# A change to a kernel

A Trainium2 kernel in raw Bass. Each change is traced through the code before it is run; then its result is given, and at the end why.

## The inputs

From the reference program:

~~~python
kernel_name = 'mk_adaln_d1_jaxref_r8_2b9e6b'
~~~

The reference program's inputs, by name, type and shape:

~~~text
L0_attn_x: float32 [16, 512, 128]
L0_attn_ln_g: float32 [128]
L0_attn_ln_b: float32 [128]
L0_attn_Wq: float32 [128, 1024]
L0_attn_Wk: float32 [128, 1024]
L0_attn_Wv: float32 [128, 1024]
L0_attn_Wo: float32 [1024, 128]
L0_ffn_w_gate: float32 [352, 128]
L0_ffn_w_up: float32 [352, 128]
L0_ffn_w_down: float32 [128, 352]
L0_c: float32 [16, 128]
L0_wmod: float32 [128, 768]
~~~

## The kernel

This version passes the check below. Parts that the changes do not touch are left out, as marked.

~~~python
from contextlib import ExitStack
import numpy as np
import concourse.bass as bass
from concourse import mybir
F32 = mybir.dt.float32
I32 = mybir.dt.int32
ALU = mybir.AluOpType
ACT = mybir.ActivationFunctionType
AX_X = mybir.AxisListType.X
P = 128
B = 16
NC = 4
D = 128
# ... lines 14 to 18 left out
SA, CA, GA, SB, CB, GB = range(NMOD)
LN_EPS = 1e-5
RIDGE_EPS = 1e-4
DECAY = 0.9
SCALE = 0.125
FI = 352
QB = 16
NBF = D // QB
NBI = FI // QB
MIDS = (0.25, 0.75, 1.25, 1.75, 2.5, 3.5, 5.0)
STEPS = (0.5, 0.5, 0.5, 0.5, 1.0, 1.0, 2.0)
FI_CHUNKS = [(0, 128), (128, 128), (256, FI - 256)]
GB_N = 4
G = B // GB_N
T = GB_N * NC
# ... lines 34 to 41 stand in the diff
    def inc(self, ins):
        ins.then_inc(self.sem, 1)
        self.n += 1
        return self.n
    def wait(self, n=None):
        self.eng.wait_ge(self.sem, self.base + (self.n if n is None else n))
    def link(self, ins):
        self.inc(ins)
        self.wait()
def make_identity(nc, pool, ident, sem, count, value=1.0, offset=0):
    nc.gpsimd.memset(ident, 0.0).then_inc(sem, 1)
    pool.wait_ge(sem, count + 1)
    nc.gpsimd.affine_select(out=ident, in_=ident, compare_op=ALU.not_equal, fill=value, base=-offset,
                            pattern=[[-1, ident.shape[1]]], channel_multiplier=1).then_inc(sem, 1)
def bcast(ap, dim, n):
    a = ap.unsqueeze(dim)
    shape = list(a.shape)
    shape[dim] = n
    return a.to_broadcast(shape)
def token_stats(nc, ch, x, raw, mv, done):
    for t in range(NC):
        ch.inc(nc.vector.bn_stats(raw[:, t], x[:, t]))
    wait_apart(ch.eng, ch.sem, ch.base + ch.n)
    for t in range(NC):
        last = nc.vector.bn_aggr(mv[:, t], raw[:, t:t + 1])
    last.then_inc(done, 1)
def rsqrt_on_pool(nc, pool, rstd, var, nhalf, sem, n):
    nc.gpsimd.tensor_scalar(rstd, var, LN_EPS, None, ALU.add).then_inc(sem, 1)
    pool.wait_ge(sem, n + 1)
    return nc.gpsimd.tensor_tensor(rstd, rstd, nhalf, ALU.pow)
def front_pass(nc, x, ln_g, ln_b, c, wmod, s_mod, s_c, s_xnt, s_base):
    with ExitStack() as ctx:
        sb = lambda name, shape, dt=F32: ctx.enter_context(nc.sbuf_tensor("f_" + name, shape, dt))
        ps = lambda name, shape: ctx.enter_context(nc.psum_tensor("f_" + name, shape, F32))
        sem = lambda name: ctx.enter_context(nc.semaphore("f_" + name))
        ident = sb("ident", [P, P])
        c_sb, c_act, c_t = sb("c", [B, D]), sb("c_act", [B, D]), sb("c_t", [P, B])
        wmod_sb = sb("wmod", [P, NMOD, D])
        mod, mabs, msgn = sb("mod", [B, NMOD, D]), sb("mabs", [B, D]), sb("msgn", [B, D])
        lng, lnb = sb("lng", [P, D]), sb("lnb", [P, D])
        nhalf = sb("nhalf", [P, NC])
        two = lambda name, shape: [sb(f"{name}{s}", shape) for s in range(2)]
        xs, hs, ns = (two(n, [P, GB_N, NC, D]) for n in ("x", "h", "xn"))
        xt, cm, bs = (two(n, [P, GB_N, NC, D]) for n in ("xt", "cm", "base"))
        md = two("md", [P, GB_N, 3, D])
        raw = sb("raw", [P, GB_N, NC, 6])
        mv, rstd, nm = two("mv", [P, GB_N, NC, 2]), two("rstd", [P, GB_N, NC]), two("nm", [P, GB_N, NC])
        p_t = [ps(f"pt{i}", [P, NC, D]) for i in range(2)]
        p_c = [ps(f"pc{i}", [P, NC, D]) for i in range(2)]
        p_m, p_ct = ps("pm", [B, 2, BANK]), ps("pct", [P, B])
        ident_ok, const_in = sem("ident_ok"), sem("const_in")
        c_silu, c_turned, c_t_ok, mod_mm, mod_raw = (sem(n) for n in ("c_silu", "c_turned", "c_t_ok", "mod_mm", "mod_raw"))
        mod_ready, mod_out = sem("mod_ready"), sem("mod_out")
        x_in = [sem(f"x_in{s}") for s in range(2)]
        saved = [sem(f"saved{s}") for s in range(2)]
        stat_ok, rstd_ok, nm_ok, hat_ok = (sem(n) for n in ("stat_ok", "rstd_ok", "nm_ok", "hat_ok"))
        pool_chain, dve_chain = sem("pool_chain"), sem("dve_chain")
        xn_ok, base_ok, mm_ok, evac_ok = (sem(n) for n in ("xn_ok", "base_ok", "mm_ok", "evac_ok"))
        LOADS, STORES = 16 * 2 * GB_N, 16 * 3 * GB_N
        AHEAD, EVAC_AHEAD = 2 * GB_N, 2
        CONSTS = 16 * 4
        with nc.Block() as block:
            @block.sync
            def _(sp):
                sp.dma_start(c_sb[:], c).then_inc(const_in, 16)
                sp.dma_start(wmod_sb[:], wmod.rearrange("k (m d) -> k m d", m=NMOD)).then_inc(const_in, 16)
                sp.dma_start(lng[:], ln_g.partition_broadcast(P)).then_inc(const_in, 16)
                sp.dma_start(lnb[:], ln_b.partition_broadcast(P)).then_inc(const_in, 16)
                sp.wait_ge(mod_ready, 1)
                sp.dma_start(s_mod, mod[:]).then_inc(mod_out, 16)
                sp.wait_ge(mod_out, 16)
                def load(g, s):
                    for bb in range(GB_N):
                        b = g * GB_N + bb
                        sp.wait_ge(base_ok, b + 1)
                        sp.dma_start(xs[s][:, bb], x[b].rearrange("(c p) d -> p c d", p=P)).then_inc(x_in[s], 16)
                        sp.dma_start(md[s][:, bb], s_mod[b, 0:3, :].partition_broadcast(P)).then_inc(x_in[s], 16)
                def store(g, s):
                    for bb in range(GB_N):
                        b = g * GB_N + bb
                        sp.wait_ge(evac_ok, b + 1 + EVAC_AHEAD)
                        sp.dma_start(s_xnt[b], xt[s][:, bb]).then_inc(saved[s], 16)
                        sp.dma_start(s_c[b], cm[s][:, bb]).then_inc(saved[s], 16)
                        sp.wait_ge(base_ok, b + 1 + AHEAD)
                        sp.dma_start(s_base[b], bs[s][:, bb]).then_inc(saved[s], 16)
# ... lines 127 to 129 left out
                    for s in range(2):
                        store(gg * 2 + s, s)
                        load(gg * 2 + (s + 2), s)
                for s in range(2):
                    store(G - 2 + s, s)
                for s in range(2):
                    sp.wait_ge(saved[s], STORES * (G // 2 + 1))
            @block.gpsimd
            def _(pool):
                make_identity(nc, pool, ident[:], ident_ok, 0)
                nc.gpsimd.memset(nhalf[:], -0.5).then_inc(pool_chain, 1)
                pool.wait_ge(pool_chain, 1)
                with pool.Fori(0, G) as g:
                    for k in range(2):
                        for bb in range(GB_N):
                            n = g * (2 * GB_N) + (k * GB_N + bb)
                            wait_apart(pool, stat_ok, n + 1)
                            rsqrt_on_pool(nc, pool, rstd[k][:, bb], mv[k][:, bb, :, 1], nhalf[:], pool_chain,
                                          n + 1).then_inc(rstd_ok, 1)
            @block.scalar
            def _(act):
                act.wait_ge(const_in, CONSTS)
                nc.scalar.activation(c_act[:], c_sb[:], ACT.Silu).then_inc(c_silu, 1)
                act.wait_ge(c_turned, 1)
                nc.scalar.activation(c_t[:], p_ct[:], ACT.Copy).then_inc(c_t_ok, 1)
                act.wait_ge(mod_mm, 1)
                nc.scalar.activation(mod[:].rearrange("b (i m) d -> b i (m d)", i=2), p_m[:, :, 0:3 * D], ACT.Copy).then_inc(mod_raw, 1)
                with act.Fori(0, G // 2) as gg:
                    for s in range(2):
                        g = gg * 2 + s
                        for k, (src, dst) in enumerate(((xs[s], hs[s]), (hs[s], ns[s]))):
                            for bb in range(GB_N):
                                act.wait_ge(nm_ok, g * (2 * GB_N) + (k * GB_N + bb + 1))
# ... lines 163 to 165 left out
                                last.then_inc(hat_ok, 1)
                        act.wait_ge(saved[s], gg * STORES + STORES)
# ... lines 168 to 196 left out
            def _(dve):
                ch = Chain(dve, dve_chain)
                dve.sem_inc(base_ok, AHEAD)
                dve.sem_inc(evac_ok, EVAC_AHEAD)
                for s in range(2):
                    dve.sem_inc(saved[s], STORES)
# ... lines 203 to 206 left out
                    ch.link(nc.vector.tensor_scalar(msgn[:], mod[:, m], 0.0, 2.0, ALU.is_ge, ALU.mult))
                    ch.link(nc.vector.tensor_scalar(msgn[:], msgn[:], -1.0, None, ALU.add))
                    ch.link(nc.vector.tensor_tensor(mod[:, m], msgn[:], mabs[:], ALU.mult))
                ch.inc(nc.vector.tensor_scalar(mod[:, CA], mod[:, CA], 1.0, None, ALU.add))
                nc.vector.tensor_scalar(mod[:, CB], mod[:, CB], 1.0, None, ALU.add).then_inc(mod_ready, 1)
                first = ch.n
                per_group = GB_N * (2 * NC + 2 + 2)
                with dve.Fori(0, G // 2) as gg:
                    for s in range(2):
                        g = gg * 2 + s
                        if s == 0:
                            ch.base = gg * (2 * per_group)
                            ch.n = first
                        x_, h_, n_, m_ = xs[s], hs[s], ns[s], md[s]
                        dve.wait_ge(x_in[s], gg * LOADS + LOADS)
                        for bb in range(GB_N):
                            token_stats(nc, ch, x_[:, bb], raw[:, bb], mv[0][:, bb], stat_ok)
                        for k in range(2):
                            for bb in range(GB_N):
                                dve.wait_ge(rstd_ok, g * (2 * GB_N) + (k * GB_N + bb + 1))
                                nc.vector.scalar_tensor_tensor(nm[k][:, bb], mv[k][:, bb, :, 0], -1.0, rstd[k][:, bb],
                                                               ALU.mult, ALU.mult).then_inc(nm_ok, 1)
                            for bb in range(GB_N):
                                dve.wait_ge(hat_ok, g * (2 * GB_N) + (k * GB_N + bb + 1))
                                if k == 0:
                                    ch.link(nc.vector.tensor_tensor(h_[:, bb], h_[:, bb], bcast(m_[:, bb, CA], 1, NC), ALU.mult))
                                    ch.link(nc.vector.tensor_tensor(h_[:, bb], h_[:, bb], bcast(m_[:, bb, SA], 1, NC), ALU.add))
                                    token_stats(nc, ch, h_[:, bb], raw[:, bb], mv[1][:, bb], stat_ok)
                                else:
                                    ch.link(nc.vector.tensor_tensor(n_[:, bb], n_[:, bb], bcast(lng[:], 1, NC), ALU.mult))
                                    nc.vector.tensor_tensor(n_[:, bb], n_[:, bb], bcast(lnb[:], 1, NC), ALU.add).then_inc(xn_ok, 1)
                                    if bb == 0:
                                        dve.wait_ge(saved[s], gg * STORES + STORES)
                                    ch.link(nc.vector.tensor_tensor(bs[s][:, bb], h_[:, bb], bcast(m_[:, bb, GA], 1, NC), ALU.mult))
                                    nc.vector.tensor_tensor(bs[s][:, bb], bs[s][:, bb], x_[:, bb], ALU.add).then_inc(base_ok, 1)
                    made = ch.n - first
                assert made == 2 * (GB_N * (2 * NC + 2 + 2)), made
def fp4_blocks(nc, ch, v, amax, scale, inv, step):
    nb = v.shape[1]
    ch.link(nc.vector.tensor_reduce(amax, v, op=ALU.max, axis=AX_X, apply_absolute_value=True))
    ch.link(nc.vector.tensor_scalar(scale, amax, 1.0 / 6.0, 1e-12, ALU.mult, ALU.max))
    ch.link(nc.vector.reciprocal(inv, scale))
    ch.link(nc.vector.tensor_tensor(v, v, bcast(inv, 2, QB), ALU.mult))
    ch.link(nc.vector.tensor_scalar(step.bitcast(I32), v.bitcast(I32), 0x7F800000, None, ALU.bitwise_and))
# ... lines 251 to 259 left out
    ch.link(nc.vector.tensor_reduce(amax, v3, op=ALU.max, axis=AX_X, apply_absolute_value=True))
# ... lines 261 to 276 left out
def ffn_pass(nc, w_gate, w_up, w_down, s_mod, s_x1, out):
    with ExitStack() as ctx:
        sb = lambda name, shape, dt=F32: ctx.enter_context(nc.sbuf_tensor("m_" + name, shape, dt))
        ps = lambda name, shape: ctx.enter_context(nc.psum_tensor("m_" + name, shape, F32))
        sem = lambda name: ctx.enter_context(nc.semaphore("m_" + name))
        NW = len(FI_CHUNKS)
# ... lines 283 to 289 left out
        S = 4
        xs = [sb(f"x{s}", [P, NC, D]) for s in range(S)]
# ... lines 292 to 294 left out
        sg = [sb(f"sg{s}", [P, NC, FI]) for s in range(2)]
        hh = [sb(f"hh{s}", [P, NC, FI]) for s in range(2)]
        hht = [sb(f"hht{s}", [P, NW, NC, P]) for s in range(2)]
        ys = [sb(f"y{s}", [P, NC, D]) for s in range(2)]
        raw = sb("raw", [P, S, NC, 6])
        mv, rstd, nm = sb("mv", [P, S, NC, 2]), sb("rstd", [P, S, NC]), sb("nm", [P, S, NC])
        amax, scale, inv = (sb(n, [P, NC * NBI]) for n in ("amax", "scale", "inv"))
        step = sb("step", [P, NC * FI])
        p_ht = ps("pht", [P, NC, D])
        p_g = [ps(f"pg{i}", [P, BANK]) for i in range(2)]
        p_u = [ps(f"pu{i}", [P, BANK]) for i in range(2)]
        p_hht = [ps(f"phht{i}", [P, NC, P]) for i in range(2)]
        p_y = ps("py", [P, NC, D])
        ident_ok, w_dma, w_q, w_turned, w_ok = (sem(n) for n in ("ident_ok", "w_dma", "w_q", "w_turned", "w_ok"))
        x_in = [sem(f"x_in{s}") for s in range(S)]
        saved = [sem(f"saved{s}") for s in range(2)]
        stat_ok, rstd_ok, nm_ok, hat_ok, pool_chain, dve_chain = (
            sem(n) for n in ("stat_ok", "rstd_ok", "nm_ok", "hat_ok", "pool_chain", "dve_chain"))
        hq_ok, ht_mm, ht_ok, gate_mm, silu_ok, hh_ok, hhq_ok, hht_mm, hht_ok, y_mm, y_ok = (
            sem(n) for n in ("hq_ok", "ht_mm", "ht_ok", "gate_mm", "silu_ok", "hh_ok", "hhq_ok", "hht_mm", "hht_ok", "y_mm", "y_ok"))
        NWEIGHTS = 2 * NW + 1
        with nc.Block() as block:
            @block.sync
            def _(sp):
                for i, w in enumerate((w_gate, w_up)):
                    for k, (at, n) in enumerate(FI_CHUNKS):
                        sp.dma_start(w_in[NW * i + k][0:n, :], w[at:at + n, :]).then_inc(w_dma, 16)
                sp.dma_start(w_in[2 * NW][:], w_down).then_inc(w_dma, 16)
                def load(b, s):
                    sp.wait_ge(y_ok, b + 1)
                    sp.dma_start(xs[s][:], s_x1[b]).then_inc(x_in[s], 16)
                    sp.dma_start(md[s][:], s_mod[b, 3:6, :].partition_broadcast(P)).then_inc(x_in[s], 16)
                def store(b, s):
                    sp.wait_ge(y_ok, b + 1 + S)
                    sp.dma_start(out[b].rearrange("(c p) d -> p c d", p=P), ys[s % 2][:]).then_inc(saved[s % 2], 16)
                for s in range(S):
                    load(s, s)
                with sp.Fori(0, B // S - 1) as bg:
                    for s in range(S):
                        store(bg * S + s, s)
                        load(bg * S + (s + S), s)
                for s in range(S):
                    store(B - S + s, s)
                for s in range(2):
                    sp.wait_ge(saved[s], 16 * (B // 2 + 1))
            @block.gpsimd
            def _(pool):
                make_identity(nc, pool, ident[:], ident_ok, 0)
                nc.gpsimd.memset(nhalf[:], -0.5).then_inc(pool_chain, 1)
                pool.wait_ge(pool_chain, 1)
                with pool.Fori(0, B // S) as bg:
                    for s in range(S):
                        b = bg * S + s
                        wait_apart(pool, stat_ok, b + 1)
                        rsqrt_on_pool(nc, pool, rstd[:, s], mv[:, s, :, 1], nhalf[:], pool_chain, b + 1).then_inc(rstd_ok, 1)
            @block.scalar
            def _(act):
                for i in range(2 * NW):
                    at, n = FI_CHUNKS[i % NW]
                    act.wait_ge(w_turned, i + 1)
                    nc.scalar.activation(w_gu[:, i // NW, at:at + n], p_g[i % 2][:, 0:n], ACT.Copy).then_inc(w_ok, 1)
                for k, (at, n) in enumerate(FI_CHUNKS):
                    act.wait_ge(w_turned, 2 * NW + k + 1)
                    nc.scalar.activation(w_dn[0:n, k], p_g[k % 2][0:n, 0:D], ACT.Copy).then_inc(w_ok, 1)
                def normalise(b, s):
                    act.wait_ge(nm_ok, b + 1)
                    for t in range(NC):
                        last = nc.scalar.activation(hs[s][:, t], xs[s][:, t], ACT.Identity,
                                                    bias=nm[:, s, t:t + 1], scale=rstd[:, s, t:t + 1])
                    last.then_inc(hat_ok, 1)
                with act.Fori(0, B // S) as bg:
                    for s in range(S):
                        normalise(bg * S + s, s)
                    for s in range(S):
# ... lines 369 to 374 left out
                        for k, (at, n) in enumerate(FI_CHUNKS):
# ... lines 376 to 378 left out
            def _(pe):
# ... lines 380 to 387 left out
                for k, (at, n) in enumerate(FI_CHUNKS):
                    pe.wait_ge(w_ok, 2 * NW + k - 1)
                    nc.tensor.transpose(p_g[k % 2][0:n, 0:D], w_in[2 * NW][:, at:at + n], ident[:]).then_inc(w_turned, 1)
# ... lines 391 to 401 left out
                def down(b, s):
                    pe.wait_ge(hhq_ok, b + 1)
                    for k, (at, n) in enumerate(FI_CHUNKS):
                        pe.wait_ge(hht_ok, b * NW + (k + 1))
                        for t in range(NC):
                            last = nc.tensor.transpose(p_hht[(NW * s + k) % 2][0:n, t], hh[s % 2][:, t, at:at + n], ident[:])
# ... lines 408 to 410 left out
                    for t in range(NC):
                        for k, (at, n) in enumerate(FI_CHUNKS):
# ... lines 413 to 419 left out
            def _(dve):
                ch = Chain(dve, dve_chain)
                dve.sem_inc(y_ok, S)
                dve.sem_inc(hh_ok, 2)
                dve.sem_inc(hht_ok, 2)
                for s in range(2):
                    dve.sem_inc(saved[s], 16)
# ... lines 427 to 432 left out
                def finish(b, s):
                    dve.wait_ge(y_mm, b + 1)
                    dve.wait_ge(saved[s % 2], ((b - s) + (s - s % 2)) * 8 + 16)
                    ch.link(nc.vector.tensor_tensor(ys[s % 2][:], p_y[:], bcast(md[s][:, 2], 1, NC), ALU.mult))
                    nc.vector.tensor_tensor(ys[s % 2][:], ys[s % 2][:], xs[s][:], ALU.add).then_inc(y_ok, 1)
                def modulate(b, s):
                    dve.wait_ge(hat_ok, b + 1)
                    ch.link(nc.vector.tensor_tensor(hs[s][:], hs[s][:], bcast(md[s][:, 1], 1, NC), ALU.mult))
                    ch.link(nc.vector.tensor_tensor(hs[s][:], hs[s][:], bcast(md[s][:, 0], 1, NC), ALU.add))
                    n = NC * NBF
                    fp4_blocks(nc, ch, hs[s][:].rearrange("p t (b k) -> p (t b) k", k=QB), amax[:, 0:n], scale[:, 0:n], inv[:, 0:n],
                               step[:, 0:n * QB].rearrange("p (b k) -> p b k", k=QB)).then_inc(hq_ok, 1)
                def combine(b, s):
                    for t in range(NC):
                        dve.wait_ge(silu_ok, b * NC + (t + 1))
                        last = nc.vector.tensor_tensor(hh[s % 2][:, t], sg[s % 2][:, t], p_u[t % 2][:, 0:FI], ALU.mult)
                        last.then_inc(hh_ok, 1)
                    dve.wait_ge(hh_ok, b * NC + (NC + 2))
                    n = NC * NBI
                    fp4_blocks(nc, ch, hh[s % 2][:].rearrange("p t (b k) -> p (t b) k", k=QB), amax[:, 0:n], scale[:, 0:n], inv[:, 0:n],
                               step[:, 0:n * QB].rearrange("p (b k) -> p b k", k=QB)).then_inc(hhq_ok, 1)
                with dve.Fori(0, B // S) as bg:
                    ch.base, ch.n = bg * per_loop, first
                    for s in range(S):
                        dve.wait_ge(x_in[s], bg * 32 + 32)
                        token_stats(nc, ch, xs[s], raw[:, s], mv[:, s], stat_ok)
                    for s in range(S):
                        b = bg * S + s
                        dve.wait_ge(rstd_ok, b + 1)
                        nc.vector.scalar_tensor_tensor(nm[:, s], mv[:, s, :, 0], -1.0, rstd[:, s], ALU.mult, ALU.mult).then_inc(nm_ok, 1)
                    modulate(bg * S, 0)
                    for s in range(S):
                        if s + 1 < S:
                            modulate(bg * S + (s + 1), s + 1)
                        if s >= 1:
                            finish(bg * S + (s - 1), s - 1)
                        combine(bg * S + s, s)
                    finish(bg * S + (S - 1), S - 1)
                    made = ch.n - first
                assert made == S * (NC + 2 + 8 + 8 + 1), made
NQ = T * HP
RING = 7
class Units:
    def __init__(self, eng, banks, filled, emptied):
        self.eng, self.banks, self.filled, self.emptied = eng, banks, filled, emptied
        self.n, self.base = 0, 0
    def fill(self, k=1, apart=False):
        at = [self.banks[(self.n + i) % RING] for i in range(k)]
        self.n += k
        if not (isinstance(self.base, int) and self.n <= RING):
            if apart:
                wait_apart(self.eng, self.emptied, self.base + (self.n - RING))
            else:
                self.eng.wait_ge(self.emptied, self.base + (self.n - RING))
        return at if k > 1 else at[0]
    def empty(self):
        bank = self.banks[self.n % RING]
        self.n += 1
        self.eng.wait_ge(self.filled, self.base + self.n)
# ... lines 492 to 499 stand in the diff
        sem = lambda name: ctx.enter_context(nc.semaphore("a_" + name))
        ident, decay, top, shift = (sb(n, [P, P]) for n in ("ident", "decay", "top", "shift"))
        wk, wv = sb("wk", [P, H, DH]), sb("wv", [P, H, DH])
        wkt, wvt, wqt = (sb(n, [P, HP, P]) for n in ("wkt", "wvt", "wqt"))
        wo = sb("wo", [P, HP, D])
        gram = sb("gram", [P, NQ, DH])
        work = sb("work", [P, NQ, DH])
        pair = sb("pair", [P, NQ, DH])
        ck = [pair[:, 32 * i:32 * i + 32, :].rearrange("p (t h) c -> p t (h c)", t=2) for i in range(2)]
        blocks = sb("blocks", [P, 2, 2, HB, HB])
        piv = sb("piv", [P, 2])
        scaled = sb("scaled", [P, 2, HB])
        out_t, out_b = sb("out_t", [P, 2, QB, HB]), sb("out_b", [P, 2, QB, QB])
# ... lines 513 to 518 left out
        wvec = sb("wvec", [P, 2, DH])
        prod = out_t[:].rearrange("p s a b -> p (s a b)")
        xnt = [sb(f"xnt{i}", [P, NC, D]) for i in range(2)]
        base_in = [sb(f"base_in{i}", [P, NC, D]) for i in range(2)]
        ga = [sb(f"ga{i}", [P, 1, D]) for i in range(2)]
        y_sb = sb("y_sb", [P, NC, D])
        banks = [ctx.enter_context(nc.psum_tensor(f"a_bank{i}", [P, BANK], F32)) for i in range(RING)]
        ident_ok, w_in, consts_ok = sem("ident_ok"), sem("w_in"), sem("consts_ok")
        filled, emptied = sem("filled"), sem("emptied")
        cg_in, cg_used = [sem(f"cg_in{i}") for i in range(2)], sem("cg_used")
        cc_in, cc_used = sem("cc_in"), sem("cc_used")
        lead_in, lead_out = sem("lead_in"), sem("lead_out")
        schur_in, schur_out = sem("schur_in"), sem("schur_out")
        basis_in, basis_out = sem("basis_in"), sem("basis_out")
        tail_in = [sem(f"tail_in{i}") for i in range(2)]
        y_out, x1_ok = sem("y_out"), sem("x1_ok")
        saved = [sem(f"saved{i}") for i in range(2)]
        pool_chain, dve_chain = sem("pool_chain"), sem("dve_chain")
        def rows(s, half):
            return slice(s * DH, s * DH + DH) if half is None else slice(s * DH + half * HB, s * DH + half * HB + HB)
        ROWS_SAFE = ((0, 0), (1, 0), (0, 1), (1, 1))
        class Tensor:
            def __init__(self, pe):
                self.pe, self.u, self.at = pe, Units(pe, banks, filled, emptied), {}
            def done(self, last):
                last.then_inc(filled, 1)
            def weights(self):
                self.pe.wait_ge(w_in, 16 * 4)
                for w in (wk, wv, None):
                    for half in range(2):
                        bank = self.u.fill()
                        for i in range(4):
                            hp = 4 * half + i
                            src = xa[:, hp, :] if w is None else w[:, 2 * hp:2 * hp + 2, :].rearrange("p h d -> p (h d)")
                            last = nc.tensor.transpose(bank[:, i * P:(i + 1) * P], src, ident[:])
                        self.done(last)
            def gram_stage(self, g):
                def load_and_scale(tp):
                    bb = tp // 2
                    if tp % 2 == 0:
                        self.pe.wait_ge(cg_in[bb % 2], (g * 2 + (bb // 2 + 1)) * 16)
                    for i in range(2):
                        for half in range(2):
# ... lines 562 to 564 left out
                            self.done(last)
                    self.at["ck", tp] = self.u.mark()
                def project(tp):
                    self.u.need(self.at["ck", tp])
                    for half in range(2):
# ... lines 570 to 575 left out
                        self.done(last)
# ... lines 577 to 583 left out
                self.at["gram"] = self.u.mark()
            def cg_used(self):
                self.u.need(self.u.mark())
                self.pe.sem_inc(cg_used, 1)
            def to_problems(self, src, mark):
                self.u.need(mark)
                for jb in range(HB // 4):
                    bank = self.u.fill()
                    for i in range(4):
                        last = nc.tensor.transpose(bank[:, i * P:(i + 1) * P], src[:, :, 4 * jb + i], ident[:])
                    self.done(last)
            def from_problems(self):
                for jb in range(HB // 4):
                    bank = self.u.fill()
                    for i in range(4):
                        last = nc.tensor.transpose(bank[:, i * P:(i + 1) * P],
                                                   blocks[:, :, :, :, 4 * jb + i].rearrange("p s h r -> p (s h r)"), ident[:])
                    self.done(last)
            def lead_extract(self, g):
                self.to_problems(gram, self.at["gram"])
            def lead_return(self, g):
                self.pe.wait_ge(lead_out, g + 1)
# ... lines 606 to 612 stand in the diff
                        for i in range(16):
                            q = 32 * k + 16 * b + i
                            a_, b_ = work[rows(s, 0), q, HB:DH], gram[rows(s, 0), q, HB:DH]
                            nc.tensor.matmul(two[b][rows(s, 0), i * HB:(i + 1) * HB], a_, b_, start=True, stop=True)
                            last = nc.tensor.matmul(two[b][rows(s, 1), i * HB:(i + 1) * HB], b_, a_, start=True, stop=True)
                        if s == 1:
                            self.done(last)
                    self.at["t", k] = self.u.mark()
                def s_units(k):
                    self.u.need(self.at["t", k])
                    two = self.u.fill(2)
                    for b in range(2):
                        q = 32 * k + 16 * b
                        nc.tensor.matmul(two[b][:].rearrange("p (q c) -> p q c", c=HB), shift[:], gram[:, q:q + 16, HB:DH],
                                         start=True, stop=False, skip_group_check=True)
                    for b, s in ROWS_SAFE:
                        for i in range(16):
                            q = 32 * k + 16 * b + i
                            last = nc.tensor.matmul(two[b][rows(s, 0), i * HB:(i + 1) * HB], gram[rows(s, 0), q, HB:DH],
                                                    work[rows(s, 0), q, 0:HB], start=False, stop=True, skip_group_check=True)
                        if s == 1:
                            self.done(last)
                t_units(0)
                for k in range(NQ // 32):
                    if k + 1 < NQ // 32:
                        t_units(k + 1)
                    s_units(k)
                self.at["schur"] = self.u.mark()
                self.to_problems(work, self.at["schur"])
            def schur_return(self, g):
                self.pe.wait_ge(schur_out, g + 1)
# ... lines 644 to 650 stand in the diff
                        for i in range(16):
                            q = 32 * k + 16 * b + i
                            last = nc.tensor.matmul(two[b][rows(s, 1), i * HB:(i + 1) * HB], pair[rows(s, 1), q, HB:DH],
                                                    work[rows(s, 1), q, 0:HB], start=True, stop=True)
                        if s == 1:
                            self.done(last)
                    self.at["v", k] = self.u.mark()
                def n_units(k):
                    self.u.need(self.at["v", k // 2])
                    two = self.u.fill(2)
                    for b in range(2):
                        q = 16 * k + 8 * b
                        nc.tensor.matmul(two[b][:].rearrange("p (q c) -> p q c", c=DH)[:, :, 0:HB], top[:], pair[:, q:q + 8, HB:DH],
                                         start=True, stop=False, skip_group_check=True)
                    for b, s in ROWS_SAFE:
# ... lines 666 to 669 left out
                        if s == 1:
                            self.done(last)
# ... lines 672 to 677 left out
                self.at["inverse"] = self.u.mark()
            def moments(self, src, mark):
                if mark is not None:
                    self.u.need(mark)
                for tb in range(T // 4):
# ... lines 683 to 686 left out
                    self.done(last)
                return self.u.mark()
            def down_to_heads(self, w, src, mark):
                self.u.need(mark)
                for half in range(2):
# ... lines 692 to 696 left out
                                                    src[:, :, h * R:(h + 1) * R], start=True, stop=True)
                    self.done(last)
                return self.u.mark()
            def up_to_model(self, w, src, mark):
                self.u.need(mark)
                for k in range(2):
                    two = self.u.fill(2)
                    for b in range(2):
                        for i in range(4):
                            hp = 4 * k + i
                            last = nc.tensor.matmul(two[b][:, i * P:(i + 1) * P].rearrange("p (t r) -> p t r", r=R), w[rows(b, None), hp, :],
                                                    src[rows(b, None)].rearrange("p (t h) r -> p t h r", h=HP)[:, :, hp, :],
                                                    start=True, stop=True)
# ... lines 710 to 716 stand in the diff
                        q = 64 * b + i
                        last = nc.tensor.matmul(two[b][rows(s, None), i * R:(i + 1) * R], pair[rows(s, None), q, :],
                                                src[rows(s, None), q, :], start=True, stop=True)
                    if s == 1:
                        self.done(last)
                return self.u.mark()
            def subspace(self, g):
                self.pe.wait_ge(cc_in, (g + 1) * 16 * GB_N)
                m = self.moments(lambda t: wv[:, :, 0:R], None)
                m = self.down_to_heads(wk, xa, m)
                m = self.apply_inverse(ya, m)
                m = self.up_to_model(wvt, yb, m)
                m = self.moments(lambda t: xa[:, t], m)
                m = self.down_to_heads(wk, xb, m)
                m = self.apply_inverse(ya, m)
                self.u.need(m)
                self.turn(lambda r: yb[:, :, r])
            def turn(self, src):
                for rb in range(R // 4):
# ... lines 736 to 738 left out
                    self.done(last)
                return self.u.mark()
            def output(self, g):
# ... lines 742 to 744 left out
                self.u.need(mu)
                self.pe.sem_inc(basis_used, 1)
# ... lines 747 to 752 left out
                self.u.need(m)
                self.pe.sem_inc(cc_used, 1)
                m = self.down_to_heads(wv, xb, m)
                m = self.up_to_model(wo, yb, m)
                for buf, mark in ((xc, mp), (xa, m)):
                    self.u.need(mark)
                    for tb in range(T // 4):
# ... lines 760 to 762 left out
                        self.done(last)
                m = self.u.mark()
                for c in range(NC):
                    self.u.need(m)
# ... lines 767 to 769 left out
                                         xb[:].rearrange("p (b c) d -> p b c d", c=NC)[:, :, c - 1],
                                         start=True, stop=False, skip_group_check=True)
                    for bb in range(GB_N):
                        t = NC * bb + c
                        last = nc.tensor.matmul(bank[:, bb * P:(bb + 1) * P], xc[:, t], xa[:, t], start=(c == 0), stop=True,
                                                skip_group_check=True)
                    self.done(last)
                    m = self.u.mark()
                self.u.need(m)
                for bb in range(GB_N):
                    self.pe.wait_ge(tail_in[bb % 2], (g * 2 + (bb // 2 + 1)) * 48)
                    bank = self.u.fill()
                    for c in range(NC):
                        last = nc.tensor.matmul(bank[:, c * P:(c + 1) * P], xnt[bb % 2][:, c], xb[:, NC * bb + c], start=True, stop=True)
                    self.done(last)
        class Scalar:
            def __init__(self, act):
                self.act, self.u = act, Units(act, banks, filled, emptied)
            def move(self, out, view, scale=1.0, part=slice(0, P), last=True):
                ins = nc.scalar.activation(out, view, ACT.Copy, scale=scale)
                if last:
                    ins.then_inc(emptied, 1)
            def flag(self, sem_):
                self.act.wait_ge(emptied, self.u.base + self.u.n)
                self.act.sem_inc(sem_, 1)
            def weights(self):
                for dst in (wkt, wvt, wqt):
                    for half in range(2):
                        bank = self.u.empty()
                        self.move(dst[:, 4 * half:4 * half + 4], bank[:].rearrange("p (h m) -> p h m", m=P))
            def gram_stage(self, g):
                def ck_units(tp):
                    for i in range(2):
                        for half in range(2):
# ... lines 804 to 815 left out
            def to_problems(self, half, done):
# ... lines 817 to 820 left out
                self.flag(done)
# ... lines 822 to 934 left out
        def run(eng, e):
# ... lines 936 to 941 left out
            with eng.Fori(0, G - 1) as g:
                e.u.base = g * UNITS
                walk(e, g, False, False)
            assert e.u.n - start == UNITS and UNITS % RING == 0, e.u.n - start
            e.u.base = (G - 1) * UNITS
# ... lines 947 to 950 left out
        with nc.Block() as block:
            @block.sync
            def _(sp):
# ... lines 954 to 963 left out
                    for bb in range(GB_N):
                        sp.dma_start(cc[:, NC * bb:NC * bb + NC], s_c[g * GB_N + bb]).then_inc(cc_in, 16)
                def tail(g):
                    for bb in range(GB_N):
                        b = g * GB_N + bb
                        i = bb % 2
                        sp.wait_ge(x1_ok, b + 1)
                        sp.dma_start(xnt[i][:], s_xnt[b]).then_inc(tail_in[i], 16)
                        sp.dma_start(base_in[i][:], s_base[b]).then_inc(tail_in[i], 16)
                        sp.dma_start(ga[i][:], s_mod[b, GA:GA + 1, :].partition_broadcast(P)).then_inc(tail_in[i], 16)
                        if bb >= 1:
                            store(b - 1, 1 - i)
                    store(g * GB_N + (GB_N - 1), (GB_N - 1) % 2)
                def store(b, i):
                    sp.wait_ge(x1_ok, b + 1 + 2)
                    sp.dma_start(s_x1[b], base_in[i][:]).then_inc(saved[i], 16)
                    wait_apart(sp, saved[i], 8 * (b - i) + 16)
                load_c(0)
                load_cc(0)
                with sp.Fori(0, G - 1) as g:
                    load_c(g + 1)
                    tail(g)
                    load_cc(g + 1)
                tail(G - 1)
            @block.gpsimd
            def _(pool):
                make_identity(nc, pool, ident[:], ident_ok, 0)
                make_identity(nc, pool, decay[:], ident_ok, 2, DECAY)
                make_identity(nc, pool, top[:], ident_ok, 4)
                make_identity(nc, pool, shift[:], ident_ok, 6, offset=HB)
                pool.wait_ge(ident_ok, 8)
                nc.gpsimd.memset(top[rows(0, 1), :], 0.0).then_inc(ident_ok, 1)
                pool.wait_ge(ident_ok, 9)
                nc.gpsimd.memset(top[rows(1, 1), :], 0.0).then_inc(consts_ok, 1)
                def combine(b, i, g2):
                    pool.wait_ge(y_out, b + 1)
                    pool.wait_ge(tail_in[i], g2)
                    nc.gpsimd.tensor_tensor(y_sb[:], y_sb[:], ga[i][:].to_broadcast([P, NC, D]), ALU.mult).then_inc(pool_chain, 1)
                    pool.wait_ge(pool_chain, b + 1)
# ... lines 1003 to 1014 left out
            def _(dve):
                ch = Chain(dve, dve_chain)
                V = nc.vector
                dve.sem_inc(x1_ok, 2)
                dve.sem_inc(cg_used, 2)
                dve.sem_inc(cc_used, 1)
# ... lines 1021 to 1023 left out
                def invert(half, done):
# ... lines 1025 to 1048 left out
                    V.tensor_copy(m[:, :, h:HB, 0:h], m[:, :, 0:h, h:HB].rearrange("p s r c -> p s c r")).then_inc(done, 1)
# ... lines 1050 to 1057 left out
                def lead(g):
# ... lines 1059 to 1064 left out
                def orthogonalise(g):
# ... lines 1066 to 1085 left out
                    dve.sem_inc(basis_out, 1)
# ... lines 1087 to 1090 left out
                lead(0)
                first = ch.n
                with dve.Fori(0, G - 1) as g:
                    ch.base, ch.n = g * LINKS, first
                    schur(g)
                    lead(g + 1)
# ... lines 1097 to 1099 left out
                ch.base, ch.n = (G - 1) * LINKS, first
# ... lines 1101 to 1124 left out
~~~

## The check

Each version is built for the chip and then run in the instruction-level simulator with its race detector on. The run must end, and the outputs must be finite and agree with the reference within bounds. A version can fail by a data race, a semaphore race, a deadlock, NaN or inf, wrong values, a read of memory that it has not written, or a refusal by the build. The simulator fills memory that was never written with NaN and refuses most reads of bytes that still belong to an earlier tile. The race detector takes semaphore waits and drains, with what follows from them, as order. Queue order serves between TensorE's matmuls and transposes, except in the row-tile case below; on another engine it does not order a compute instruction's write after an earlier compute instruction's read, whatever the distance. It also counts as data races, when nothing orders them, two engines on one PSUM bank and 32-partition quadrant, reads included; two matmuls from different row tiles of one tiling mode into one bank and quadrant; and two Pool instructions in which different Q7 cores both read or both write the same 16 partitions, the cores being counted from each operand's start partition. A wait on an engine's compute instruction covers its earlier compute instructions. Most reads of SBUF or PSUM bytes last written under another tensor's name are refused, padding included.

## Change 1, to the kernel above

~~~diff
--- before.py
+++ after.py
@@ -34,8 +34,8 @@
 HB = 32
 BANK = 512
 def wait_apart(eng, sem, count):
+    eng.wait_ge(sem, 1)
     eng.wait_ge(sem, count)
-    eng.wait_ge(sem, 1)
 class Chain:
     def __init__(self, eng, sem):
         self.eng, self.sem, self.n, self.base = eng, sem, 0, 0
@@ -492,8 +492,11 @@
         return bank
     def mark(self):
         return self.n
-    def need(self, mark):
-        self.eng.wait_ge(self.emptied, self.base + mark)
+    def need(self, mark, apart=False):
+        if apart:
+            wait_apart(self.eng, self.emptied, self.base + mark)
+        else:
+            self.eng.wait_ge(self.emptied, self.base + mark)
 def attention_pass(nc, Wq, Wk, Wv, Wo, s_mod, s_c, s_xnt, s_base, s_x1):
     with ExitStack() as ctx:
         sb = lambda name, shape, dt=F32: ctx.enter_context(nc.sbuf_tensor("a_" + name, shape, dt))
@@ -606,7 +609,7 @@
                 self.from_problems()
                 self.at["lead"] = self.u.mark()
             def schur(self, g):
-                self.u.need(self.at["lead"])
+                self.u.need(self.at["lead"], apart=True)
                 def t_units(k):
                     two = self.u.fill(2, apart=True)
                     for n, (b, s) in enumerate(ROWS_SAFE):
@@ -644,7 +647,7 @@
                 self.from_problems()
                 self.at["sback"] = self.u.mark()
             def assemble(self, g):
-                self.u.need(self.at["sback"])
+                self.u.need(self.at["sback"], apart=True)
                 def v_units(k):
                     two = self.u.fill(2, apart=True)
                     for b, s in ROWS_SAFE:
@@ -710,7 +713,7 @@
                         self.done(last)
                 return self.u.mark()
             def apply_inverse(self, src, mark):
-                self.u.need(mark)
+                self.u.need(mark, apart=True)
                 two = self.u.fill(2, apart=True)
                 for b, s in ROWS_SAFE:
                     for i in range(64):
~~~

### Trace

1. Hunks in the diff's order.
   - `wait_apart`: the two waits trade places, so `wait_ge(sem, 1)` precedes `wait_ge(sem, count)`. Callers visible: `token_stats` (dve_chain), the two Pool loops (stat_ok), `Units.fill(apart=True)` (emptied), `store` in the attention pass (saved[i]).
   - `Units.need` gains `apart=False`; when true it calls `wait_apart` on `emptied` with `base + mark`.
   - `schur`, `assemble`, `apply_inverse`: `need(..., apart=True)`, adding one `wait_ge(emptied, 1)` each on TensorE. No buffer, bank, shape or increment changes.

2. Does the swap change what is known afterwards? Both forms wait for `sem >= 1` and `sem >= count`. The visible uses of these semaphores are increments and `wait_ge`; none is decremented or cleared in the printed lines. A conjunction of two thresholds on a rising counter holds at the same moment in either order, and the stronger threshold is still waited for before the consumer. The printed code emits each as its own `wait_ge` on the engine.

3. Can the leading wait for 1 block where the old order did not? It could only if count were 0 or less, and even then the old helper also waited for 1.
   - Front pass, Pool: g=0, k=0, bb=0 gives n=0, so waits 1 then 1. A middle trip g=1, k=1, bb=2 gives n=8+6=14, so 1 then 15. The last, g=3, k=1, bb=3, gives n=31, so 1 then 32. DVE increments stat_ok once per `token_stats`, 8 times per group, 32 in all over G=4.
   - FFN pass, Pool: b=0 waits 1 and 1; b=15 waits 1 and 16. DVE gives 16 increments.
   - `token_stats`: four `ch.inc` come before the wait, so count is at least 4. The increments come from earlier instructions on the same DVE queue, which need nothing later.
   No deadlock arises here.

4. The attention `store` is the most delicate: `saved[i]` is a DMA semaphore, and a DMA raises it by up to sixteen separate steps.
   - b=0, i=0: the DMA of `base_in[0]` increments by 16; the waits are 1 and then 8*0+16=16. The first may pass while bytes are in flight.
   - b=2, i=0: 8*2+16=32, with the previous 16 already awaited. b=15, i=1: 8*14+16=128, the eighth store on slot 1.
   The Trainium skill's DMA page warns that only the full 16 means the data has landed. Nothing is issued between the two waits, and the full count is the second, so no load of `base_in[i]` can slip in. This concern is closed by `eng.wait_ge(sem, count)` now standing last.

5. Is the early wait for 1 a semaphore race, met by different increments?
   - saved[i]: `store` waits for its own count before the next store on that slot, so one DMA at a time is outstanding on each semaphore. For b=0 that single DMA meets both thresholds; from b=2 the value 16 has already been observed by the same SP.
   - stat_ok and dve_chain: the printed increments come from DVE alone, in chain order.
   - emptied: the printed increment is in `Scalar.move`, on ACT. Parts of the ACT class are left out. The wait for 1 is old news on TensorE by the time of `schur`, since `gram_stage` has already run `need(self.at["ck", tp])`.

6. Could the order of waits matter to row tiles? `t_units` starts with matmuls in row tile 0 and goes on to row tile 64 through ROWS_SAFE, and queue order does not serve across row tiles of one tiling mode that write one bank and quadrant. The question is whether the count wait, now adjacent to the first matmul, still covers the matmuls with s=1.
   Take the schedule for k: t0, t1, s0, t2, s1, t3. Counting units after the lead mark L: t0 ends at L+2, t1 at L+4, s0 at L+6, t2 at L+8, s1 at L+10, t3 at L+12. t3 waits for L+5, while the last `need` (in s1) gave only L+4. So for t3 the fill wait is essential: its second bank, unit L+11, reuses the bank of the unit that brought emptied to L+5.
   If the wait held only the first matmul, the s=1 writes to partitions 64-127 of that bank could meet ACT's read of s0. The printed code, however, issues `wait_ge` on the engine, not on an instruction. The Trainium skill's VectorE page counts a wait among the instructions that the sequencer handles alone. A wait in TensorE's stream holds every later dispatch, whichever row tile follows. Folding a wait into the next matmul is not shown in any printed line, so no failure can be rested on it. Some doubt remains, since the helper's name suggests such a motive.

7. The added `need` waits. In `schur`, TensorE now issues emptied>=1, emptied>=base+lead mark, emptied>=1, emptied>=fill count. The same holds in `assemble` with the sback mark and in `apply_inverse` with the mark passed to it. All marks are unchanged and positive. The earlier fills were already passed to ACT by `self.done(last)`, so ACT can empty them without a later TensorE action. The fills and moves are not counted differently, so `e.u.n - start == UNITS` keeps its value.

8. Legality and names. `apart` is a parameter with a default, so the other calls of `need` are unaffected; `wait_apart` is defined at module level before `Units`. In `need`, `self.eng`, `self.emptied` and `self.base` all exist. `base` may be a loop expression, and `base + mark` was formed that way before. No memory is allocated and no operand changes, so no unwritten read or space limit is touched.

9. Weighing. No wait is removed, no threshold lowered and no increment moved; deadlock, wrong values and unwritten reads have no route. The riskiest place is t3's s=1 matmuls into the bank of s0, closed by `wait_apart(self.eng, self.emptied, self.base + (self.n - RING))`, whose strong wait still precedes them all in TensorE's stream. The remaining risk is a data race there if the wait were tied to one matmul alone. The forecast is that the version passes.

Verdict before the run: it passes the check (chance of passing: 70 in 100).

### Result

The version failed with a semaphore race.

~~~text
SemaphoreRace: SP (I-13257) waits for semaphore $143 a_saved0 >= 1, which can be met part-way through SP (I-1152) (incremented it to 16): on hardware the wait may pass before all of it has landed.
~~~

## Why change 1 failed

Another version passed the same check. Against the failing version (the hunks that bear on the fault; 12 others are left out):

~~~diff
--- before.py
+++ after.py
@@ -33,9 +33,9 @@
 T = GB_N * NC
 HB = 32
 BANK = 512
-def wait_apart(eng, sem, count):
-    eng.wait_ge(sem, 1)
+def wait_apart(eng, sem, count, passed):
     eng.wait_ge(sem, count)
+    eng.sem_inc(passed, 1)
 class Chain:
     def __init__(self, eng, sem):
         self.eng, self.sem, self.n, self.base = eng, sem, 0, 0
@@ -980,7 +980,7 @@
                 def store(b, i):
                     sp.wait_ge(x1_ok, b + 1 + 2)
                     sp.dma_start(s_x1[b], base_in[i][:]).then_inc(saved[i], 16)
-                    wait_apart(sp, saved[i], 8 * (b - i) + 16)
+                    wait_apart(sp, saved[i], 8 * (b - i) + 16, passed)
                 load_c(0)
                 load_cc(0)
                 with sp.Fori(0, G - 1) as g:
~~~

The swap puts `eng.wait_ge(sem, 1)` ahead of `eng.wait_ge(sem, count)`. In the attention `store`, `sem` is a DMA semaphore: `sp.dma_start(s_x1[b], base_in[i][:]).then_inc(saved[i], 16)`, followed at once by `wait_apart(sp, saved[i], 8 * (b - i) + 16)`.

For the first store on slot 0, b=0 and i=0, SP waits for `saved[0]` >= 1 and then >= 16. The count starts at 0 and that one DMA carries it to 16, so the value 1 is a partial count. The message says so: a wait for 1 that can be met part-way through the DMA that "incremented it to 16". It names the semaphore and the DMA; that this is the store with b=0 is likely.

The rule comes from the message and agrees with the Trainium skill's DMA page: engines finish independently, and only the full 16 means all data landed. Before the change the full count was awaited first, so the wait for 1 came only after all sixteen increments.

The repair deletes `eng.wait_ge(sem, 1)` and leaves the full-count wait; `eng.sem_inc(passed, 1)` follows it. That removes the partial wait itself. By the code a chip would not be harmed: nothing is issued between the two waits, and the second requires 16. Only the checker objects.

The trace in hindsight. Step 5 went wrong. It put the right question to `saved[i]`, then closed it with "one DMA at a time is outstanding" and "that single DMA meets both thresholds". This assumed that one DMA counts as one increment.

Step 4 had already written that such a semaphore rises by "up to sixteen separate steps" and that the wait for 1 "may pass while bytes are in flight". It cleared the place because the full count stands last. That answers the harm to data, but the check also fails a version for a semaphore race, which the message describes as a wait that can be met part-way through a DMA's increment, and the threshold 1 lies strictly between 0 and 16. With b=0 in `8 * (b - i) + 16`, the printed code shows both numbers.

Step 2's argument, that both thresholds hold at the same moment in either order, is true of the state afterwards but says nothing about each wait taken alone. Its result therefore could not clear a semaphore race. The unit counts of step 6 (t3 waiting for L+5 after a `need` of L+4) are right and unconnected with the failure. Step 9 inherits the error of step 5: it names a data race at t3 as the only remaining risk and leaves the wait on `saved[i]` out.

To carry over. When waits on a DMA semaphore are reordered or added, check each wait by itself: a wait that can be met part-way through a DMA's increment, as one for 1 can when nothing earlier has covered that DMA, is refused here, even if the full wait follows directly.
